# A change to a kernel

A Trainium2 kernel in raw Bass. Each change is traced through the code before it is run; then its result is given, and at the end why.

## The inputs

From the reference program:

~~~python
kernel_name = 'mk_macaron_d1_jaxref_r8_c5fa5e'
_drawn_inputs = setup_inputs
def setup_inputs(seed: int=0):
    np.random.seed(seed)
    _w = jnp.asarray
    def _L0_attn_setup():
        import jax, jax.numpy as jnp
        import numpy as np
        import math
        T = 0.28
        EPS = 1e-06
        D_MODEL = 128
        N_HEADS = 16
        D_K = D_MODEL // N_HEADS
        def compute_radius(t, epsilon):
            raw = math.sqrt(4.0 * t * math.log(1.0 / epsilon))
            return max(int(math.ceil(raw * 2.0)), 1)
        RADIUS = compute_radius(T, EPS)
        WIN = RADIUS + 1
        key = jax.random.key(seed)
        ks = jax.random.split(key, 5)
        B, S = (2, 512)
        x = jax.random.normal(ks[0], (B, S, D_MODEL), dtype=jnp.float32)
        scale = 1.0 / math.sqrt(D_MODEL)
        Wq = jax.random.normal(ks[1], (D_MODEL, D_MODEL), dtype=jnp.float32) * scale
        Wk = jax.random.normal(ks[2], (D_MODEL, D_MODEL), dtype=jnp.float32) * scale
        Wv = jax.random.normal(ks[3], (D_MODEL, D_MODEL), dtype=jnp.float32) * scale
        Wo = jax.random.normal(ks[4], (D_MODEL, D_MODEL), dtype=jnp.float32) * scale
        return {'x': x, 'Wq': Wq, 'Wk': Wk, 'Wv': Wv, 'Wo': Wo}
    _L0_attn_in = _L0_attn_setup()
    def _L0_ffn_setup():
        import jax, jax.numpy as jnp
        import numpy as np
        D = 128
        H = 512
        E = 8
        K = 2
        B, S = (4, 256)
        key = jax.random.key(seed)
        ks = jax.random.split(key, 8)
        def lin(k, fan_in, shape):
            bound = 1.0 / np.sqrt(fan_in)
            return jax.random.uniform(k, shape, jnp.float32, -bound, bound)
        return {'x': jax.random.normal(ks[0], (B, S, D), jnp.float32), 'Wg': lin(ks[1], D, (D, E)), 'bg': lin(ks[2], D, (E,)), 'W1': lin(ks[3], D, (E, D, H)), 'b1': lin(ks[4], D, (E, H)), 'W2': lin(ks[5], H, (E, H, D)), 'b2': lin(ks[6], H, (E, D))}
    _L0_ffn_in = _L0_ffn_setup()
    _d = {'L0_attn_x': _L0_attn_in['x'], 'L0_attn_Wq': _L0_attn_in['Wq'], 'L0_attn_Wk': _L0_attn_in['Wk'], 'L0_attn_Wv': _L0_attn_in['Wv'], 'L0_attn_Wo': _L0_attn_in['Wo'], 'L0_ffn_Wg': _L0_ffn_in['Wg'], 'L0_ffn_bg': _L0_ffn_in['bg'], 'L0_ffn_W1': _L0_ffn_in['W1'], 'L0_ffn_b1': _L0_ffn_in['b1'], 'L0_ffn_W2': _L0_ffn_in['W2'], 'L0_ffn_b2': _L0_ffn_in['b2']}
    _x0 = _d['L0_attn_x']
    _d['L0_attn_x'] = jax.random.normal(jax.random.fold_in(jax.random.key(seed), 1), (32, 256, 128), dtype=_x0.dtype)
    del _x0
    return _d
def setup_inputs(seed=0):
    import zlib
    import numpy as np
    out = dict(_drawn_inputs(seed))
    spreads = {}
    factors = {'L0_ffn_bg': 4.247, 'L0_ffn_b1': 8.0, 'L0_ffn_b2': 6.171}
    for name, (base, spread) in spreads.items():
        noise = np.random.default_rng([zlib.crc32(name.encode()), seed]).standard_normal(out[name].shape)
        drawn = base * np.exp(spread * noise) if base else spread * noise
        out[name] = jnp.asarray(drawn.astype(out[name].dtype))
    for name, factor in factors.items():
        out[name] = (out[name] * factor).astype(out[name].dtype)
    return out
~~~

## The kernel

This version passes the check below. Parts that the changes do not touch are left out, as marked.

~~~python
from contextlib import ExitStack
import concourse.bass as bass
from concourse import mybir
F32 = mybir.dt.float32
F16 = mybir.dt.float16
BF16 = mybir.dt.bfloat16
I32 = mybir.dt.int32
U32 = mybir.dt.uint32
ALU = mybir.AluOpType
ACT = mybir.ActivationFunctionType
X = mybir.AxisListType.X
P = 128
D = 128
E = 8
H = 512
HC = H // P
# ... lines 17 to 24 left out
J = 16
C = 4
JC = J // C
CH = 8
JH = J // CH
# ... lines 30 to 36 stand in the diff
PARTS = ((0, 1), (2, 3))
LOADS = 4
# ... lines 39 to 73 stand in the diff
        next(streams[name], None)
    for stream in streams.values():
        for _ in stream:
            pass
class Steps:
    def __init__(self, eng, sem):
        self.eng, self.sem, self.n = eng, sem, 0
    def did(self, ins):
        ins.then_inc(self.sem, 1)
        self.n += 1
# ... lines 84 to 86 left out
class Tile:
    def __init__(self, f, p, at, first_of_part, first_in_map, n_tiles):
        self.p, self.at = p, at
# ... lines 90 to 96 stand in the diff
    G = N // (P * J)
    NP = len(PARTS)
    GROUP = P * J
    TILES = G * J
    HT = [(2 * GROUP * len(gs) - E) // SLOT_TILE + E for gs in PARTS]
    FIRST = [sum(HT[:p]) for p in range(NP)]
    IN_MAP = [sum(-(-n // LOADS) * LOADS for n in HT[:p]) for p in range(NP)]
    MAP = IN_MAP[-1] + -(-HT[-1] // LOADS) * LOADS
    NT = sum(HT)
    HT_MAX = max(HT)
    REGION = [GROUP * len(gs) + TAIL for gs in PARTS]
    SLOTS = [E * n + SPARE * SLOT_TILE for n in REGION]
    PART_OF = [p for p, gs in enumerate(PARTS) for g in gs]
# ... lines 110 to 118 stand in the diff
            return ctx.enter_context(nc.sbuf_tensor(name, shape, dt))
        def sem(name):
            return ctx.enter_context(nc.semaphore(name))
        def sems(name, n):
            return [sem(f"{name}{i}") for i in range(n)]
# ... lines 124 to 141 left out
        slots_all = sb("slots_all", [P, TILES * 2], U32)
        stats = sb("stats", [P, J // 2, 6], F32)
        rstd = sb("rstd", [P, 2, J], F32)
        var_eps = sb("var_eps", [P, 2, J], F32)
        std = sb("std", [P, 2, J], F32)
# ... lines 147 to 153 stand in the diff
        top = sb("top", [P, 2, J], F32)
        cand = sb("cand", [P, J * E], F32)
# ... lines 156 to 162 left out
        slot_base = sb("slot_base", [P, E], F32)
        slot_f = sb("slot_f", [P, J * 2], F32)
        y_in = sb("y_in", [P, J // 2, 2, D], F32)
# ... lines 166 to 173 left out
        y_sb = sb("y_sb", [P, 4, 2, D], F32)
        xsT = sb("xsT", [P, 4, 2, SLOT_TILE], F16)
        counts_i = sb("counts_i", [P, E], I32)
        n_tiles_i = sb("n_tiles_i", [P, E], I32)
        n_tiles = sb("n_tiles", [P, E], F32)
        earlier = sb("earlier", [P, (E + 1) * E], F32)
        plan_t = sb("plan_t", [P, (E + 1) * E], F32)
# ... lines 181 to 193 stand in the diff
        b2_again = score[:].rearrange("p j w h -> p (j w h)")[:, E * D:2 * E * D].bitcast(F16)[:, 0:E * D]
        b1_rows = score[:].rearrange("p j w h -> p (j w h)")[0:E * HC, 2 * E * D:2 * E * D + P]
        class PlanScratch:
            def __init__(self, p):
                e1, n, row = E + 1, HT[p], xn_flat[0:1, :]
                self.begun = row[:, 0:(e1 + 1) * n]
# ... lines 200 to 209 stand in the diff
        turn_bank = bank[4:6]
        logit_bank, rank_bank = bank[4], bank[5]
# ... lines 212 to 217 left out
        pool_step = sem("pool_step")
# ... lines 219 to 232 left out
        hi_ready = sem("hi_ready")
        hl_ready = sem("hl_ready")
# ... lines 235 to 244 stand in the diff
        keys_multiplied = sem("keys_multiplied")
        channels_added = sem("channels_added")
# ... lines 247 to 256 left out
        out_stored = sem("out_stored")
        xsT_loaded = sems("xsT_loaded", 4)
        h_done = sem("h_done")
        h_gelu = sem("h_gelu")
        h_hi = sem("h_hi")
# ... lines 262 to 273 stand in the diff
        def carry_waits(eng):
            eng.sem_inc(waits_carried)
        NORMS = [(1, 0)] + [step for g in range(G) for step in ([(1, g + 1)] if g + 1 < G else []) + [(0, g)]]
        ROUTES_BEFORE = list(range(G)) + [G + sum(kind == 0 for kind, _ in NORMS[:i]) for i in range(len(NORMS))]
# ... lines 278 to 288 left out
        def _(sp):
            sp.dma_start(x_sb[:, 0:J * D], x_v[0]).then_inc(x_loaded, DMA)
            for dst, src in ((wg_sb[:], Wg), (bg_bc[:], bg.rearrange("(o e) -> o e", o=1).to_broadcast([P, E])),
# ... lines 292 to 295 left out
                sp.dma_start(dst, src).then_inc(consts_loaded, DMA)
            for g in range(1, G):
                sp.wait_ge(x_loaded, g * DMA)
                sp.dma_start(x_sb[:, g * J * D:(g + 1) * J * D], x_v[g]).then_inc(x_loaded, DMA)
                if g == 1:
                    sp.dma_start(w_stage[:, 0:BLOCKS // 2].rearrange("p (e c) d -> p e (c d)", e=E),
# ... lines 302 to 315 stand in the diff
            def load_x(t):
# ... lines 317 to 363 stand in the diff
                               pattern=[[1, P]], channel_multiplier=-1).then_inc(pool_step, 1)
            pool.affine_select(out=window_mask[:].rearrange("p (j w) -> p j w", w=W),
                               in_=window_mask[:].rearrange("p (j w) -> p j w", w=W), compare_op=ALU.is_ge,
                               fill=LOW, base=-RADIUS, pattern=[[1, RADIUS], [1, W]],
                               channel_multiplier=0).then_inc(pool_step, 1)
            pool.affine_select(out=earlier[:].rearrange("o (e f) -> o e f", f=E),
                               in_=earlier[:].rearrange("o (e f) -> o e f", f=E), compare_op=ALU.is_gt,
                               fill=0.0, base=0, pattern=[[1, E + 1], [-1, E]],
                               channel_multiplier=0).then_inc(pool_step, 1)
            pool.iota(e_iota[:].rearrange("p (j e) -> p j e", e=E), [[0, J], [1, E]], base=0,
                      channel_multiplier=0, allow_small_or_imprecise_dtypes=True).then_inc(pool_step, 1)
            pool.iota(part_i[:], [[0, 1]], base=0, channel_multiplier=1).then_inc(pool_step, 1)
            for p in range(NP):
                pool.iota(region[:, p, :], [[REGION[p], E + 1]], base=0, channel_multiplier=0,
                          allow_small_or_imprecise_dtypes=True).then_inc(pool_step, 1)
            pool.iota(tile_no[:], [[1, HT_MAX]], base=0, channel_multiplier=0,
                      allow_small_or_imprecise_dtypes=True).then_inc(pool_step, 1)
            pool.memset(ones16[:], 1.0).then_inc(pool_step, 1)
            pool.memset(chosen[:], 0.0).then_inc(pool_step, 1)
            pool.memset(slot_base[:], 0.0).then_inc(pool_step, 1)
            pool.memset(xnT[:], 0.0).then_inc(pool_step, 1)
            pool.wait_ge(pool_step, POOL_STEPS)
# ... lines 386 to 425 stand in the diff
                    yield from scatter_rows(0, g)
# ... lines 427 to 437 stand in the diff
                act.wait_ge(var_ready, r + 1)
                act.activation(std[:, kind, :], var_eps[:, kind, :], ACT.Sqrt).then_inc(std_ready, 1)
                yield
# ... lines 441 to 447 stand in the diff
                        ins = act.activation(xn[:, j, :], xt_of[r][j], ACT.Identity,
                                             bias=shift[:, kind, j:j + 1], scale=rstd[:, kind, j:j + 1])
                    ins.then_inc(xn_ready, 1)
                    yield
            def copy_xnT(r):
                for c in range(C):
                    act.wait_ge(xn_turned, r * C + (c + 1))
# ... lines 455 to 466 stand in the diff
                act.activation(gate_exp[:], gate_exp[:], ACT.Exp).then_inc(gate_exped, 1)
                yield
            def copy_qkv(g):
                for k in range(KV):
# ... lines 471 to 474 left out
                    act.copy(qkv[:, k, lo:3 * D], turn_bank[k % 2][:, lo:3 * D]).then_inc(qkv_ready, 1)
                    if k % 2:
                        yield
            def exponentials(g, h):
                mine = score[:, h * J // 2:(h + 1) * J // 2]
                act.wait_ge(score_ready, g * 2 + (h + 1))
                act.activation(mine, mine, ACT.Exp, scale=SCORE_SCALE).then_inc(prob_ready, 1)
# ... lines 482 to 493 left out
            def round_weights(part):
                n = BLOCKS // 2
                act.wait_ge(w_loaded, 2 * DMA)
# ... lines 497 to 499 left out
            for g in range(G):
                for r in (norm_before_route(0, g), norm_before_attention(g), norm_before_route(1, g)):
                    xt_of[r] = [xt(g * J + j) for j in range(J)]
            def first_pass(g):
# ... lines 504 to 511 stand in the diff
                act.wait_ge(pool_step, POOL_STEPS)
                act.wait_ge(consts_loaded, N_CONSTS * DMA)
# ... lines 514 to 524 left out
                for kind, g in NORMS:
# ... lines 526 to 530 left out
                    else:
# ... lines 532 to 539 stand in the diff
                        act.wait_ge(plan_ready, t.n // NT * NP + t.p + 1)
                    if t.at % LOADS == 0:
                        of_these = experts_of(mybir.EngineType.Activation, t)
                    e = of_these[t.at % LOADS]
# ... lines 544 to 560 left out
        def _(pe):
            def norm(r, route_logits=False):
                for c in range(C):
                    pe.wait_ge(xn_ready, r * C + (c + 1))
                    if c >= 2:
                        pe.wait_ge(xnT_ready, r * C + (c - 1))
# ... lines 567 to 570 left out
                if route_logits:
                    pe.wait_ge(xnT_ready, (r + 1) * C)
# ... lines 573 to 587 left out
            def make_qkv(g):
                pe.wait_ge(xnT_ready, (norm_before_attention(g) + 1) * C)
# ... lines 590 to 666 left out
            def experts():
# ... lines 668 to 680 left out
                def down(t, e):
                    if t.n >= 1:
                        pe.wait_ge(y_ready, t.n)
                    for half in range(2):
                        mine = slice(half * P, (half + 1) * P)
                        for c in range(HC):
                            if half == 0 and c % 2 == 0:
                                pe.wait_ge(h_split, 2 * t.n + (c // 2 + 1))
                            at = (e * HC + (c + E * HC)) * (2 * D)
# ... lines 690 to 699 left out
                earlier_tile = None
                for t in ALL_TILES:
                    if t.begins_late:
                        yield from down(*earlier_tile)
                    if t.at == 0:
                        pe.wait_ge(plan_ready, t.n // NT * NP + t.p + 1)
# ... lines 706 to 711 left out
                    earlier_tile = (t, e)
# ... lines 713 to 715 left out
        def _(dve):
            st, at = Steps(dve, norm_step), Steps(dve, attend_step)
            def statistics(r, t0, kind):
                if r:
                    dve.wait_ge(norm_ready, r)
                carry_waits(dve)
# ... lines 722 to 728 left out
                dve.tensor_scalar(var_eps[:, kind, :], spread[:, :, 2], 1.0 / D, LN_EPS, ALU.mult, ALU.add).then_inc(var_ready, 1)
# ... lines 730 to 733 left out
                dve.scalar_tensor_tensor(out=shift[:, kind, :], in0=mean, scalar=-1.0,
                                         in1=rstd[:, kind, :], op0=ALU.mult, op1=ALU.mult).then_inc(norm_ready, 1)
                yield
            def per_e(ap):
# ... lines 738 to 748 stand in the diff
                base = region[:, p, 0:E] if g == PARTS[p][0] else slot_base[:]
                dve.wait_ge(logits_ready, q + 1)
                st.did(dve.tensor_tensor(per_e(logits[:]), per_e(logit_bank[:, 0:J * E]),
                                         bg_bc[:].rearrange("p (o e) -> p o e", o=1).to_broadcast([P, J, E]), ALU.add))
# ... lines 753 to 770 left out
                dve.tensor_tensor(per_e(chosen[:, 0:J * E]), onehot[:, :, 0, :], onehot[:, :, 1, :],
                                  ALU.add).then_inc(chosen_ready, 1)
                st.did(dve.tensor_tensor(gate_exp[:, :, 0:E], per_e(logits[:]), bc_e(top[:, 0, :]), ALU.subtract))
                st.settle()
                dve.tensor_tensor(gate_exp[:, :, E], top[:, 1, :], top[:, 0, :], ALU.subtract).then_inc(gate_diff, 1)
# ... lines 776 to 787 left out
                dve.tensor_copy(slots_all[:, g * (J * 2):(g + 1) * (J * 2)], slot_f[:]).then_inc(slots_ready, 1)
# ... lines 789 to 795 left out
                st.did(dve.tensor_scalar(mine2[:, :, 0], gate_inv[:], 0.5 / WS, None, ALU.mult))
                st.did(dve.scalar_tensor_tensor(out=mine2[:, :, 1], in0=gate_exp[:, :, E], scalar=0.5 / WS,
                                                in1=gate_inv[:], op0=ALU.mult, op1=ALU.mult))
# ... lines 799 to 805 stand in the diff
                            ins = dve.scalar_tensor_tensor(out=xt(g * J + j), in0=y_in[:, j % (J // 2), k, :],
                                                           scalar=gates[:, at:at + 1],
                                                           in1=xt(g * J + j), op0=ALU.mult, op1=ALU.add)
# ... lines 809 to 812 left out
                    ins.then_inc(combined, 1)
# ... lines 814 to 818 left out
            def attention(g):
                HJ = J // 2
                prod_of = (0, 1, 0, 1, 0, 1, 1, 0)
                def multiply_keys(c):
                    lo = c * JH
                    dve.wait_ge(qkv_ready, g * KV + (RADIUS + (c + 1) * JH))
                    if 2 <= c < 6:
                        dve.wait_ge(channels_added, g * C + (c - 1))
# ... lines 827 to 841 left out
                def take_scores(c):
                    n = JH * W
                    dve.wait_ge(channels_added, g * C + (c + 1))
                    dve.tensor_tensor(score[:, c * JH:(c + 1) * JH].rearrange("p j w h -> p (j w) h"),
                                      score_bank[c % 2][:, 0:n * HEADS].rearrange("p (n h) -> p n h", h=HEADS),
                                      window_mask[:, c * n:(c + 1) * n].rearrange("p (n o) -> p n o", o=1)
                                      .to_broadcast([P, n, HEADS]), ALU.add).then_inc(scores_taken, 1)
                    yield
                def subtract_max(h):
                    mine = score[:, h * HJ:(h + 1) * HJ]
                    if h == 0:
                        dve.wait_ge(scores_taken, (g + 1) * C)
# ... lines 854 to 931 left out
            def split_weights(part):
                n = BLOCKS // 2
                dve.wait_ge(w_rounded, 2)
                dve.scalar_tensor_tensor(out=w_hl[:, part * n:(part + 1) * n, 1, :], in0=w_stage[:, part * n:(part + 1) * n, :],
                                         scalar=WS, in1=w_hl[:, part * n:(part + 1) * n, 0, :],
                                         op0=ALU.mult, op1=ALU.subtract).then_inc(w_split, 1)
# ... lines 938 to 941 left out
            def plan(f, p):
# ... lines 943 to 950 stand in the diff
                did(dve.tensor_copy(n_tiles[:], n_tiles_i[:]))
# ... lines 952 to 965 left out
                did(dve.tensor_reduce(m.map_f[:, 0, :], m.mine_w.rearrange("o (e n) -> o n e", n=n), X, ALU.add))
                did(dve.scalar_tensor_tensor(out=tile_row[:, cols], in0=tile_no[:, 0:n], scalar=float(SLOT_TILE),
                                             in1=m.map_f[:, 0, :], op0=ALU.mult, op1=ALU.add))
# ... lines 969 to 985 stand in the diff
                st.settle()
# ... lines 987 to 989 left out
                dve.wait_ge(consts_loaded, N_CONSTS * DMA)
                dve.wait_ge(b2_rounded, 2)
                lo = slice(B2_LO, B2_LO + 1)
                dve.scalar_tensor_tensor(out=b2_hl[lo, :], in0=b2_stage[lo, :], scalar=WS, in1=b2_again[lo, :],
                                         op0=ALU.mult, op1=ALU.subtract).then_inc(w_split, 1)
                yield
# ... lines 996 to 1003 stand in the diff
                    yield from plan(0, p)
# ... lines 1005 to 1007 left out
                for kind, g in NORMS:
                    if kind == 1:
                        yield from combine(0, g)
                        dve.wait_ge(combined, (g + 1) * C)
                        yield from statistics(norm_before_attention(g), g * J, 1)
# ... lines 1013 to 1020 stand in the diff
                    yield from combine(1, g)
            def experts():
                def split_h(t, b):
                    u = 2 * t.n + b
                    dve.wait_ge(h_hi, u + 1)
                    dve.tensor_tensor(h_hl[:, t.par, 1, 2 * b:2 * b + 2, :], h_f[:, u % H_BANKS],
                                      h_hl[:, t.par, 0, 2 * b:2 * b + 2, :], ALU.subtract).then_inc(h_split, 1)
# ... lines 1028 to 1034 stand in the diff
                        take_y(ALL_TILES[t.n - 1])
                        yield
# ... lines 1037 to 1063 left out
~~~

## The check

Each version is built for the chip and then run in the instruction-level simulator with its race detector on. The run must end, and the outputs must be finite and agree with the reference within bounds. A version can fail by a data race, a semaphore race, a deadlock, NaN or inf, wrong values, a read of memory that it has not written, or a refusal by the build. The simulator fills memory that was never written with NaN and refuses most reads of bytes that still belong to an earlier tile.

## Change 1, to the kernel above

~~~diff
--- before.py
+++ after.py
@@ -30,7 +30,11 @@
 KV = J + RADIUS
 SLOT_TILE = 256
 SPARE = 8
-TAIL = 2 * SLOT_TILE
+TAIL = SLOT_TILE
+ROW = 288
+Q = 4
+JQ = J // Q
+IDS = 8
 Y_LAG = 2
 AHEAD = 3
 DMA = 16
@@ -39,35 +43,41 @@
 BURST = 4
 B2_LO = 32
 PE_ORDER = (
-    "nnnnnnnnnnnnnnnnnnneeeeeeennnneennnneeeeeeeeneeeeeeeeeeeenneeeeeeeeeeeeeeeeeeeeeeeeeeeeeeeeeeeeeeeeeenneeeennn"
-    "neeeeeeeeeneeeeeeeeeeeeeeeeeeeeeeeeeeeeeeeeeeeeeeeeeeeeeeeeeeeeeeeeeeeeeeeeeeeeeeeeeeeeeeeeeeeeeeeeeeeeeeeeeee"
-    "eeeeeeeeeeeeeeeeeeeeeeeeeeeeeeeeeeeeeeeeeeeeeeeeeeeeeeeeeeeeeennenneeneneeneeeneeneneeaaaaneneeaaaaneneeneenee"
-    "eeeeeeeaaaeeeeneeeeneeeeaaaaeeeeneeeeneaaeeeaaaaeaaaaeaaaeeeaaaaaaaeaaaeeeaaaaanenenenananananannnanaanannnann"
-    "nnaaanaaaaaaaaaaaaaaaaaaaaaaaaaaaaaaaaaaaannaannaannnnnnnnananananaannannannnnnaaaeaaaaeaeaeeaaaaeeaaaaeaaeeae"
-    "eeeeeeeeeaaaaannaannaananaaaaaaanaaanenenenaaaaaaneneeaaneneeneeeeeeeeeeeeennaannaennnnaaaaeeeeeeaeeeeaaneeeaa"
-    "aaaaeaeaaaeeeaaaaaaaeaeeeeaaaaaaaaaeaaeeaeeeeeeeeennenneennnneeeeeeeeeeeeneeeeeeeeeeeeeeeeeeeeeeeeeeeeeeeeeeee"
+    "nnnnnnnnnnnnnnnnnnneeeeeennenneennnneeeeeeeeneeeeeeeeeeeeeeeeeeeeeeeeeeeeeeeeeeeeeeeeeeeeeeeeeeeeeeeeeeeeeeeee"
+    "eeeeeeeeeeeeeeeeeeeeeeeeeeeeeeeeeeeeeeeeeeeeeeeeeennnnnnnneeneeeeeeeeeeeeeeeeeeeeeeeeeeeeeeeeeeeeeeeeeeeeeeeee"
+    "eeeeeeeeeeeeennnneeeenneeneeneeenenneenaaaaaaaaneneeneeeneeeenaaaneeeeneeeeaeeeeaaeeeeeeeeaneeeeeeeeeeeeeeeaan"
+    "aeneaaaaaaanaaanaaaaaaanaaaaaaaaaananananenananaanannnannnnaaeneeeeeeeeeeeeeeeeeeeeeaaaeeeeeeeeeeeeaeeeeaeeeea"
+    "eeeeaeeeaaeaaaeeaaeeaaaaaaaaaaaaaaaaaaaaaannaannaannnnnnnnaaaaaaaannnnnnaaannnnaaaannanaaaaaaaaaaaaaaaaaaaaaaa"
+    "aaaaaeaaeeeaaeeeeenneenneeneeneeeneeneeneeneenanananaaaaaneneeeeeenneenaaaneennnneeeaaaeneaeeeeeeeeeeeeeeeeaea"
+    "aeeaaaaaaaeaeeeeaaaaaaaaaeaaeeaaaaaaaaeaaaeeeeeeeeeennnneennnneeeeeeeeneeeeeeeeeeeeeeeeeeeeeeeeeeeeeeeeeeeeeee"
     "eeeeeeeeeeeeeeeeeeeeeeeeeeeeeeeeeeeeeeeeeeeeeeeeeeeeeeeeeeeeeeeeeeeeeeeeeeeeeeeeeeeeeeeeeeeeeeeeeeeeeeeeeeeeee"
     "eeeeeeeeeeeeeeeeeeeeeeeeeeeeeeeeeeeeeeeeeeeeeeeeeeeeeeeeeeeeeeeeeeeeeeeee"
 )
 DVE_ORDER = (
-    "nnnnnnnnnnnnnnnnnnnnnnnnnnneneeenneeneeeneeneneennneeeneeeeeeeeeeeeeeeeeeeeeeeeeeeeeeeeeeeeeenneeneeneeneneenn"
-    "eeneeeeeeeeeeeeeeeeeeeeeeeeeeeeeeeeeeeeeeeeeeeeeeeeeeeeeeeeeeeeeeeeeeeeeeneeeeeeeeeeeeneeeeeeeeeeeeneeeeeeeeee"
-    "eeneeneeneeeneeneeeeeneeeeeeaeaeenaaaaeenannaaaeaeaeenaeeaeeeaeaeeaeeeaeeeaeaaeeaeeeaaaeeeaaeaaaaeeaaeaaaaeeaa"
-    "eaaeeeaaaannanaaaannnannaannnnaaaaaaaaaaaaaaaaaaanaaaaaaannaaaaananaaannaaaaaanananaanananananannnnaaaaaaaeaaa"
-    "eenaaaeeeaaaneeneeeneeaaeeaanaaaaaaaaannaeeaeaaaaaeeaaaeaeeaeeaeeneeaaaaeeaaeaeanaeeaneennneeaaeaeaeananaaeeaa"
-    "eaaaaeeeeaaaeaaaeanneeeneeeeneeneeneeeneeeneneenneeeeneeeeeeeeeeeeeeeeeeeeeeeeeeeeeeeeeeeeeeeeeeeeeeeeeeeeneee"
-    "eeeeeeeeeneeeeeeeeeeeeneeeeeeeeeeeeneeeeeeeeeeeeneeeeeeeeeeeeneeeeeeeeeeeeneeeeeeeeeeeneeeeeeeeeeeeeeeeeeeeeee"
-    "ennnnnnnn"
+    "nnnnnnnnnnnnnnnnnnnnnnnnnnnnnneneeenneeneeeneeneneeneeeeeeeeeeeeeeeeeeeeeeeeeeeeeeeeeeeneeeeeeeeeeeeeeeeeeeeee"
+    "eeeeeeeeeeeeeeeeeeeeeeeeennnnnnnneeeneenneeeeeeeeeennneeeeeeeeeeeeeeeeeeeeneeeeneeeneeenenneennneeeneeeeenenne"
+    "eeaeeaaaaaaaaaeaeaeanaeeaaeaeeeaeeeeaaeeeaeeaeeeeaeeeeeeeeeeeaaeaaaaaaaaaaaaaaaaaaaanneeaaanaannannnaaneeeeaee"
+    "eaeeaeeaeeaneeeaaeeeaneeeaeeeaaeeeaeeaeeeaaaneeeeaaeeaeaaaaaaannaaannannaanaaannaaaaaaaaaaaanaaaaaannaaananann"
+    "naaaaaaaaaanaaaaaaannnnaannenneeaneeanneeeeeeeeeeeeaeaeeaaaaaaaaeeanaeaaaeeaeennaaneneneanneeaeeeaeeeeaeeeaeaa"
+    "eaeaaaaaeeeeaaaenanaaaaaeaaeeaanneeeneeenneeenneeeeneenneeeeeeeeeeeeeeeeeeeeeeeeeeeeeeeeeneeeeeeeeeeeeeeenneee"
+    "eeeeeeeeeeeeneeeeneeeneeeeeeeeeeeeeeeeeeeeeeeeeeeeeeeeeeeeeeneeeeeeeeeneeeneeeeeeneeeneeeeeeeeeeeeeeeeeeeeeeee"
+    "eeeeeeeeeeeeennnnnnnn"
 )
 ACT_ORDER = (
-    "nnnnnnnnnnnnnnnnnnnnnnnnnnnenennnnnnennnneeeeeeeneenennnneeeeeeeeeeeeeeeeeeeeeennenennneeeeeeneeeeeeeeeeeeeeee"
-    "eeeeeeeeeeeeeeeeeeeeeeeeeeeeeeeeeeeeeeeeeeeeeeeeeeeeeeeeeeeeenennnneeennnnenenenenenenenennenenenenaeeeennneee"
-    "eneenneenaaeaeeenaaeeaaeennnnnanannnnnnnnnnnnnnnnnnaaaaaaaannnnnnnaannnnnnnnnnnnnnnnnnnnnnnnnaneaaeaeeeaeaeeee"
-    "eennnnnnnannannanannnennennenenneeeeannnnnnennnneeeeaaaeeneeeaaeeeaaeaeaeenennnnnnennneeeneeeeeeneeeeeeeeeeeee"
-    "eeeeeeeeeeeeeeeeeeeeeeeeeeeeeeeeeeeeeeeeeeeeeeeeeeeeeeeeeeeeeeeeeeeeeeeeeeeeeeeeeeeeeeeeeeeeeee"
+    "nnnnnnnnnnnnnnnnnnnnnnnnnnnnnnnenennnnnnennnneeeeeeeneeeeeeeeeeeeeeeeeeeeeeeneeeeeeeeeeeeeeeeeeeeeeeeeeeeeeeen"
+    "eeennnnnnnnnnnneeeeeeeeeenneeeeeeeeeeeeeeeeeeeennnnnnnennenenenenenenennnenanennennnnneeneeneeeeeeeeanaeeeeeee"
+    "aenenanananaanannnnnnnnnnnnnnnnneeeeeeaeeeeneeeeneeeeeeeeaaeaneeeaaaannnnnnnaannnnnnnnnnnnannnnnnnnnnnnnaanaaa"
+    "naaneaaeeennnnnnnenneeenenenenenenennnnneannennnnnneneennneeeneeeeeeeaaaeeeeaanenaeaeaaeenennnnnnennnneeeeeene"
+    "eeeeeeeeeeeeeeeeeeeeeneeeeeeeeeeneeeeeeeeeeeeeeeeeeeeeeeeeeeeeeeeeeeeeeeeeeeeeeeeeeeeeeeeeeeeeeeeeeeeeeeeeeeee"
+    "e"
 )
 POOL_ORDER = (
-    "ssssssssggggggggggsggggsssggssssgggggggggggggggg"
+    "ssssssssyyysyyyyyyyyysyyyyyyyyyysyyyyysssssyyyyyssssssssyyyyyyyyyyyyyyyyyyyyyyyyyyyyyyyysyyyysysyyyysyysyyysss"
+    "ssssssssyyyyyyyyysyyyyysssssssyyyyyyyysyyyyyyyysyyyyssssssyyyyyyyyyyyyyyyyyyyyyyyyyyyyyyyyyyyyyyyyyyyy"
+)
+SP_ORDER = (
+    "tttttttttttttttttttttttttttttttttttttttttttttttyytttytytytytytytttttttttttttttttttttttyyyyyytyyttttttttttttttt"
+    "tttttttttttttttttttttttttttttttyytttyttttttttttttytttyyytttytytttyttttttyyyyyyyyyy"
 )
 def take_turns(order, **streams):
     for name in order:
@@ -90,7 +100,7 @@
         self.in_map = first_in_map[p] + at
         self.n = f * n_tiles + first_of_part[p] + at
         self.ring, self.par = self.n % 4, self.n % 2
-        self.begins_late = f > 0 and at == 0
+        self.begins_late = self.n > 0 and at == 0
 def macaron(nc, x, Wq, Wk, Wv, Wo, Wg, bg, W1, b1, W2, b2, out):
     B, S, _ = x.shape
     N = B * S
@@ -110,9 +120,10 @@
     LOW_SEQ = S // J
     MAX_GROUPS = max(len(gs) for gs in PARTS)
     ALL_TILES = [Tile(f, p, at, FIRST, IN_MAP, NT) for f in range(2) for p in range(NP) for at in range(HT[p])]
-    x_sorted = [nc.dram_tensor(f"x_sorted{p}", [SLOTS[p], 2 * D], F16, kind="Internal").ap() for p in range(NP)]
-    y_rows = [nc.dram_tensor(f"y_rows{p}", [HT[p] * SLOT_TILE, D], F32, kind="Internal").ap() for p in range(NP)]
+    x_sorted = [nc.dram_tensor(f"x_sorted{p}", [SLOTS[p], ROW], F16, kind="Internal").ap() for p in range(NP)]
+    y_pairs = nc.dram_tensor("y_pairs", [2 * N, D], F32, kind="Internal").ap()
     x_v = x.flatten_outer_dims().rearrange("(g p j) d -> g p (j d)", p=P, j=J)
+    y_v = y_pairs.rearrange("(g p r) d -> g p (r d)", p=P, r=2 * J)
     out_v = out.flatten_outer_dims().rearrange("(g p j) d -> g p (j d)", p=P, j=J)
     with ExitStack() as ctx:
         def sb(name, shape, dt):
@@ -147,7 +158,7 @@
         shift = sb("shift", [P, 2, J], F32)
         xn = sb("xn", [P, J, D], F32)
         xnT = sb("xnT", [P, J, D + 2], F32)
-        hl = sb("hl", [P, 2, J // 2, 2 * D], F16)
+        hl = sb("hl", [P, 2, JQ, 2, ROW], F16)
         o_sb = sb("o_sb", [P, 2, JH, D], F32)
         oT = sb("oT", [P, 2, JH, P], F32)
         logits = sb("logits", [P, J * E], F32)
@@ -181,13 +192,13 @@
         tile_start = sb("tile_start", [P, E + 1], F32)
         region = sb("region", [P, NP, E + 1], F32)
         row_off = sb("row_off", [P, E + 1], F32)
-        row_jump = sb("row_jump", [P, E], F32)
-        y_row = sb("y_row", [P, TILES * 2], U32)
+        row_ids = sb("row_ids", [P, TILES * 2], I32)
+        tile_ids = sb("tile_ids", [P, IDS, 2, 2], F16)
         tile_no = sb("tile_no", [1, HT_MAX], F32)
         tile_expert = sb("tile_expert", [1, MAP], I32)
         tile_row = sb("tile_row", [1, MAP], I32)
-        row_ends = sb("row_ends", [1, NP * E], I32)
-        no_rows = sb("no_rows", [P, TAIL // P * 2 * D], F16)
+        row_ends = sb("row_ends", [1, 2 * NP * E], I32)
+        no_rows = sb("no_rows", [P, TAIL // P, ROW], F16)
         xn_flat = xn[:].rearrange("p j d -> p (j d)")
         w_stage = qkv[:].rearrange("p s c -> p (s c)")[:, 0:BLOCKS * P].rearrange("p (n d) -> p n d", d=P)
         b2_stage = score[:].rearrange("p j w h -> p (j w h)")[:, 0:E * D]
@@ -200,10 +211,6 @@
                 self.mine = row[:, (e1 + 1) * n:(2 * e1 + 1) * n]
                 self.mine_w = row[:, (2 * e1 + 1) * n:(3 * e1 + 1) * n]
                 self.map_f = row[:, (3 * e1 + 1) * n:(3 * e1 + 3) * n].rearrange("o (k n) -> o k n", k=2)
-                pairs = len(PARTS[p]) * J * 2
-                self.jumps = [xn_flat[:, k * pairs * (E - 1):(k + 1) * pairs * (E - 1)]
-                              .rearrange("p (n e) -> p n e", e=E - 1) for k in range(2)]
-                self.y_row_f = xn_flat[:, 2 * pairs * (E - 1):2 * pairs * (E - 1) + pairs]
         bank = [ctx.enter_context(nc.psum_tensor(f"bank{i}", [P, 512], F32)) for i in range(8)]
         H_BANKS = 3
         y_bank = bank[3][:, 0:2 * D].rearrange("p (i d) -> p i d", i=2)
@@ -235,10 +242,9 @@
         slots_ready = sem("slots_ready")
         rows_scattered = sems("rows_scattered", 2)
         plan_ready = sem("plan_ready")
-        rows_ready = sem("rows_ready")
         ends_ready = sem("ends_ready")
         tails_cleared = sems("tails_cleared", NP)
-        y_gathered = sems("y_gathered", C)
+        y_loaded = sems("y_loaded", C)
         combined = sem("combined")
         qkv_done = sem("qkv_done")
         qkv_ready = sem("qkv_ready")
@@ -262,12 +268,13 @@
         h_split = sem("h_split")
         y_done = sem("y_done")
         y_ready = sem("y_ready")
-        y_stored = sems("y_stored", 4)
+        y_scattered = sems("y_scattered", 4)
+        ids_loaded = sems("ids_loaded", IDS)
         waits_carried = sem("waits_carried")
         norm_step = sem("norm_step")
         attend_step = sem("attend_step")
         N_CONSTS = 9
-        POOL_STEPS = 18 + NP
+        POOL_STEPS = 21 + NP
         SCATTERS = J * DMA
         def xt(t, n=1):
             return x_sb[:, t * D:(t + n) * D]
@@ -302,14 +309,15 @@
                                  W1.rearrange("e d h -> d e h")).then_inc(w_loaded, DMA)
                     sp.dma_start(w_stage[:, BLOCKS // 2:].rearrange("p (e c) d -> p e c d", e=E),
                                  W2.rearrange("e (c p) d -> p e c d", p=P)).then_inc(w_loaded, DMA)
-            def clear_tails(p):
-                sp.wait_ge(ends_ready, p + 1)
+            def clear_tails(f, p):
+                sp.wait_ge(ends_ready, f * NP + p + 1)
                 for e in range(E):
-                    row = sp.value_load(row_ends[0:1, p * E + e:p * E + e + 1], min_val=0, max_val=SLOTS[p] - TAIL)
-                    sp.dma_start(x_sorted[p][bass.ds(row, TAIL), :].rearrange("(p i) c -> p (i c)", p=P),
+                    at = (f * NP + p) * E + e
+                    row = sp.value_load(row_ends[0:1, at:at + 1], min_val=0, max_val=SLOTS[p] - TAIL)
+                    sp.dma_start(x_sorted[p][bass.ds(row, TAIL), :].rearrange("(p i) c -> p i c", p=P),
                                  no_rows[:]).then_inc(tails_cleared[p], DMA)
             def rows_sorted(f, p):
-                sp.wait_ge(tails_cleared[p], (1 + E) * DMA)
+                sp.wait_ge(tails_cleared[p], (1 + (f + 1) * E) * DMA)
                 sp.wait_ge(plan_ready, f * NP + p + 1)
                 for r in range(2):
                     sp.wait_ge(rows_scattered[r], (f * G + PARTS[p][-1] + 1) * SCATTERS)
@@ -317,47 +325,59 @@
                 row = sp.value_load(tile_row[0:1, t.in_map:t.in_map + 1], min_val=0, max_val=SLOTS[t.p] - SLOT_TILE)
                 if t.n >= 4:
                     sp.wait_ge(h_done, 2 * (t.n - 3))
-                sp.dma_start_transpose(out=xsT[:, t.ring], in_=x_sorted[t.p][bass.ds(row, SLOT_TILE), :]
+                sp.dma_start_transpose(out=xsT[:, t.ring], in_=x_sorted[t.p][bass.ds(row, SLOT_TILE), 0:2 * D]
                                        ).then_inc(xsT_loaded[t.ring], DMA)
-            def store_y(t):
-                sp.wait_ge(y_ready, t.n + 1)
-                sp.dma_start(y_rows[t.p][t.at * SLOT_TILE:(t.at + 1) * SLOT_TILE, :].rearrange("(i p) d -> p i d", i=2),
-                             y_sb[:, t.ring]).then_inc(y_stored[t.ring], DMA)
+                if t.n >= IDS:
+                    sp.wait_ge(y_scattered[t.ring], (t.n - IDS) // 4 * (2 * DMA) + 2 * DMA)
+                sp.dma_start(tile_ids[:, t.n % IDS], x_sorted[t.p][bass.ds(row, SLOT_TILE), 2 * D:2 * D + 2].rearrange("(i p) c -> p i c", i=2)
+                             ).then_inc(ids_loaded[t.n % IDS], DMA)
             sp.wait_ge(pool_step, POOL_STEPS)
             for p in range(NP):
-                sp.dma_start(x_sorted[p][E * REGION[p]:, :].rearrange("(n p i) c -> p n (i c)", p=P, i=TAIL // P),
-                             no_rows[:].rearrange("p (o c) -> p o c", o=1).to_broadcast([P, SPARE * SLOT_TILE // TAIL, TAIL // P * 2 * D])
-                             ).then_inc(tails_cleared[p], DMA)
-            stored = 0
-            for t in ALL_TILES:
-                if t.at == 0:
-                    if t.n < NT:
-                        clear_tails(t.p)
-                    if t.begins_late:
-                        for earlier_tile in ALL_TILES[stored:t.n]:
-                            store_y(earlier_tile)
-                        stored = t.n
-                    rows_sorted(t.n // NT, t.p)
-                load_x(t)
-                if t.n - stored >= Y_LAG + AHEAD:
-                    store_y(ALL_TILES[stored])
-                    stored += 1
-            for t in ALL_TILES[stored:]:
-                store_y(t)
-            for g in range(G):
-                sp.wait_ge(combined, (G + g + 1) * C)
-                sp.dma_start(out_v[g], xt(g * J, J)).then_inc(out_stored, DMA)
+                sp.dma_start(x_sorted[p][E * REGION[p]:, :].rearrange("(p n) c -> p n c", p=P),
+                             no_rows[:, 0:1, :].to_broadcast([P, SPARE * SLOT_TILE // P, ROW])).then_inc(tails_cleared[p], DMA)
+            def tiles():
+                for t in ALL_TILES:
+                    if t.at == 0:
+                        clear_tails(t.n // NT, t.p)
+                        rows_sorted(t.n // NT, t.p)
+                    load_x(t)
+                    yield
+            def load_y(f, g):
+                p = PART_OF[g]
+                if g == PARTS[p][0]:
+                    for s in range(4):
+                        sp.wait_ge(y_scattered[s], 2 * DMA * len(range(s, f * NT + FIRST[p] + HT[p], 4)))
+                for c in range(C):
+                    use = (f * G + g) * C + c
+                    if use >= 2:
+                        sp.wait_ge(combined, use - 1)
+                    sp.dma_start(y_in[:, c % 2 * JC:(c % 2 + 1) * JC].rearrange("p j k d -> p (j k d)"),
+                                 y_v[g][:, c * (2 * JC * D):(c + 1) * (2 * JC * D)]).then_inc(y_loaded[c], DMA)
+                    yield
+            def results():
+                for f in range(2):
+                    for g in range(G):
+                        yield from load_y(f, g)
+                        if f:
+                            sp.wait_ge(combined, (G + g + 1) * C)
+                            sp.dma_start(out_v[g], xt(g * J, J)).then_inc(out_stored, DMA)
+                            yield
+            take_turns(SP_ORDER, t=tiles(), y=results())
             sp.wait_ge(out_stored, G * DMA)
         @block.gpsimd
         def _(pool):
             pool.memset(no_rows[:], 0.0).then_inc(pool_step, 1)
+            pool.memset(hl[:], 0.0).then_inc(pool_step, 1)
             pool.memset(ident[:], 0.0).then_inc(pool_step, 1)
             pool.memset(before16[:], 1.0).then_inc(pool_step, 1)
             pool.memset(window_mask[:], 0.0).then_inc(pool_step, 1)
             pool.memset(earlier[:], 1.0).then_inc(pool_step, 1)
             pool.memset(b2_hl[:], 0.0).then_inc(pool_step, 1)
             pool.memset(ones_b2[:], 1.0).then_inc(pool_step, 1)
-            pool.wait_ge(pool_step, 7)
+            pool.iota(row_ids[:].rearrange("p (g r) -> p g r", g=G), [[2 * GROUP, G], [1, 2 * J]], base=0,
+                      channel_multiplier=2 * J).then_inc(pool_step, 1)
+            pool.wait_ge(pool_step, 9)
+            pool.memset(no_rows[:].bitcast(I32)[:, :, D:D + 1], 2 * N).then_inc(pool_step, 1)
             pool.affine_select(out=ident[:], in_=ident[:], compare_op=ALU.not_equal, fill=1.0, base=0,
                                pattern=[[-1, P]], channel_multiplier=1).then_inc(pool_step, 1)
             pool.affine_select(out=before16[:], in_=before16[:], compare_op=ALU.is_gt, fill=0.0, base=0,
@@ -386,40 +406,31 @@
             def scatter_rows(f, g):
                 q, p = f * G + g, PART_OF[g]
                 pool.wait_ge(slots_ready, q + 1)
-                for half in range(2):
-                    pool.wait_ge(hl_ready, 2 * q + half + 1)
+                for c in range(Q):
+                    pool.wait_ge(hl_ready, Q * q + c + 1)
                     carry_waits(pool)
-                    for i in range(J):
-                        at = g * (J * 2) + half * J + i
+                    for i in range(2 * JQ):
+                        at = g * (J * 2) + c * (2 * JQ) + i
                         pool.indirect_dma_start(
-                            out=x_sorted[PART_OF[g]],
+                            out=x_sorted[p],
                             out_offset=bass.IndirectOffsetOnAxis(ap=slots_all[:, at:at + 1], axis=0),
-                            in_=hl[:, half, i // 2, :], in_offset=None).then_inc(rows_scattered[half], DMA)
+                            in_=hl[:, c % 2, i // 2, i % 2, :], in_offset=None).then_inc(rows_scattered[c % 2], DMA)
                         if (f or p) and (i + 1) % BURST == 0:
-                            pool.wait_ge(rows_scattered[half], q * SCATTERS + (i + 1) * DMA)
+                            pool.wait_ge(rows_scattered[c % 2], q * SCATTERS + (c // 2 * (2 * JQ) + i + 1) * DMA)
                             carry_waits(pool)
-                    yield
-            def gather_y(f, g):
-                p = PART_OF[g]
-                if g == PARTS[p][0]:
-                    pool.wait_ge(rows_ready, f * NP + p + 1)
-                    for s in range(4):
-                        pool.wait_ge(y_stored[s], DMA * len(range(s, f * NT + FIRST[p] + HT[p], 4)))
-                for c in range(C):
-                    use = (f * G + g) * C + c
-                    if use >= 2:
-                        pool.wait_ge(combined, use - 1)
+                            if i + 1 < 2 * JQ:
+                                yield
+                    yield
+            def scatter_y():
+                for t in ALL_TILES:
+                    pool.wait_ge(ids_loaded[t.n % IDS], (t.n // IDS + 1) * DMA)
+                    pool.wait_ge(y_ready, t.n + 1)
                     carry_waits(pool)
-                    for j in range(c * JC, (c + 1) * JC):
-                        for k in range(2):
-                            at = g * (J * 2) + j * 2 + k
-                            pool.indirect_dma_start(
-                                out=y_in[:, j % (J // 2), k, :], out_offset=None, in_=y_rows[p],
-                                in_offset=bass.IndirectOffsetOnAxis(ap=y_row[:, at:at + 1], axis=0)
-                            ).then_inc(y_gathered[c], DMA)
-                        if (f == 0 or p + 1 < NP) and 2 * (j + 1) % BURST == 0:
-                            pool.wait_ge(y_gathered[c], ((f * G + g) * JC + j % JC + 1) * (2 * DMA))
-                            carry_waits(pool)
+                    for i in range(2):
+                        pool.indirect_dma_start(
+                            out=y_pairs, out_offset=bass.IndirectOffsetOnAxis(ap=tile_ids[:, t.n % IDS, i, :].bitcast(U32), axis=0),
+                            in_=y_sb[:, t.ring, i, :], in_offset=None, bounds_check=2 * N - 1, oob_is_err=False
+                        ).then_inc(y_scattered[t.ring], DMA)
                     yield
             def scatters():
                 for g in range(G):
@@ -427,11 +438,7 @@
                 for kind, g in NORMS:
                     if kind == 0:
                         yield from scatter_rows(1, g)
-            def gathers():
-                for f in range(2):
-                    for g in range(G):
-                        yield from gather_y(f, g)
-            take_turns(POOL_ORDER, s=scatters(), g=gathers())
+            take_turns(POOL_ORDER, s=scatters(), y=scatter_y())
         @block.scalar
         def _(act):
             def norm(r, kind):
@@ -441,7 +448,7 @@
                 if r >= 1:
                     act.wait_ge(xn_turned, r * C)
                 if r >= 1:
-                    act.wait_ge(hl_ready, 2 * ROUTES_BEFORE[r])
+                    act.wait_ge(hl_ready, Q * ROUTES_BEFORE[r])
                 act.wait_ge(norm_ready, r + 1)
                 for c in range(C):
                     for j in range(c * JC, (c + 1) * JC):
@@ -455,12 +462,13 @@
                     act.copy(xnT[:, c * JC:(c + 1) * JC, 1:1 + P],
                              turn_bank[c % 2][:].rearrange("p (j n) -> p j n", n=P)).then_inc(xnT_ready, 1)
                     yield
-            def copy_hi(r, q):
+            def copy_hi(r, q, quarters):
                 act.wait_ge(xn_ready, (r + 1) * C)
-                for half in range(2):
-                    if q:
-                        act.wait_ge(rows_scattered[half], q * SCATTERS)
-                    act.copy(hl[:, half, :, 0:D], xn[:, half * (J // 2):(half + 1) * (J // 2), :]).then_inc(hi_ready, 1)
+                for c in quarters:
+                    if q or c >= 2:
+                        act.wait_ge(rows_scattered[c % 2], q * SCATTERS + c // 2 * (2 * JQ * DMA))
+                    act.copy(hl[:, c % 2, :, :, 0:D], xn[:, c * JQ:(c + 1) * JQ, :].rearrange("p j (o d) -> p j o d", o=1)
+                             .to_broadcast([P, JQ, 2, D])).then_inc(hi_ready, 1)
                     yield
             def gate_exponentials(q):
                 act.wait_ge(gate_diff, q + 1)
@@ -504,8 +512,9 @@
                 r = norm_before_route(0, g)
                 yield from norm(r, 0)
                 yield from copy_xnT(r)
-                yield from copy_hi(r, g)
+                yield from copy_hi(r, g, (0, 1))
                 yield from gate_exponentials(g)
+                yield from copy_hi(r, g, (2, 3))
             def norms():
                 act.wait_ge(b1_turned, 1)
                 act.copy(b1_cols[:], rank_bank[:, 0:E * HC]).then_inc(b1_ready, 1)
@@ -532,8 +541,9 @@
                         r = norm_before_route(1, g)
                         yield from norm(r, 0)
                         yield from copy_xnT(r)
-                        yield from copy_hi(r, G + g)
+                        yield from copy_hi(r, G + g, (0, 1))
                         yield from gate_exponentials(G + g)
+                        yield from copy_hi(r, G + g, (2, 3))
             def experts():
                 for t in ALL_TILES:
                     if t.at == 0:
@@ -738,11 +748,15 @@
                 return ap.rearrange("p (j e) -> p j e", e=E)
             def bc_e(ap):
                 return ap.rearrange("p (j o) -> p j o", o=1).to_broadcast([P, J, E])
-            def low_halves(q):
-                for half in range(2):
-                    dve.wait_ge(hi_ready, 2 * q + half + 1)
-                    dve.tensor_tensor(hl[:, half, :, D:2 * D], xn[:, half * (J // 2):(half + 1) * (J // 2), :],
-                                      hl[:, half, :, 0:D], ALU.subtract).then_inc(hl_ready, 1)
+            def low_halves(q, quarters):
+                for c in quarters:
+                    dve.wait_ge(hi_ready, Q * q + c + 1)
+                    dve.tensor_tensor(hl[:, c % 2, :, :, D:2 * D],
+                                      xn[:, c * JQ:(c + 1) * JQ, :].rearrange("p j (o d) -> p j o d", o=1).to_broadcast([P, JQ, 2, D]),
+                                      hl[:, c % 2, :, :, 0:D], ALU.subtract)
+                    at_id = q % G * (J * 2) + c * (2 * JQ)
+                    dve.tensor_copy(hl[:, c % 2].bitcast(I32)[:, :, :, D:D + 1], row_ids[:, at_id:at_id + 2 * JQ]
+                                    .rearrange("p (j k o) -> p j k o", k=2, o=1)).then_inc(hl_ready, 1)
                     yield
             def route(f, g):
                 q, p = f * G + g, PART_OF[g]
@@ -799,7 +813,7 @@
                 yield
             def combine(f, g, chunks=range(C)):
                 for c in chunks:
-                    dve.wait_ge(y_gathered[c], (f * G + g + 1) * (2 * JC * DMA))
+                    dve.wait_ge(y_loaded[c], (f * G + g + 1) * DMA)
                     for k in range(2):
                         for j in range(c * JC, (c + 1) * JC):
                             at = g * (J * 2) + 2 * j + k
@@ -943,8 +957,8 @@
                 did, e1, n, m = planned, E + 1, HT[p], PlanScratch(p)
                 start, cols = region[:, p, :], slice(IN_MAP[p], IN_MAP[p] + n)
                 st.settle()
-                if f == 0:
-                    dve.tensor_copy(row_ends[:, p * E:(p + 1) * E], slot_base[0:1, :]).then_inc(ends_ready, 1)
+                ends = (f * NP + p) * E
+                dve.tensor_copy(row_ends[:, ends:ends + E], slot_base[0:1, :]).then_inc(ends_ready, 1)
                 did(dve.tensor_tensor(plan_t[:, 0:E], slot_base[:], start[:, 0:E], ALU.subtract))
                 did(dve.tensor_scalar(counts_i[:], plan_t[:, 0:E], float(SLOT_TILE - 1), None, ALU.add))
                 did(dve.tensor_scalar(n_tiles_i[:], counts_i[:], SLOT_TILE.bit_length() - 1, None, ALU.logical_shift_right))
@@ -969,17 +983,6 @@
                 did(dve.tensor_reduce(m.map_f[:, 1, :], m.begun[:, n:E * n].rearrange("o (e n) -> o n e", n=n), X, ALU.add))
                 dve.tensor_copy(tile_expert[:, cols], m.map_f[:, 1, :]).then_inc(plan_ready, 1)
                 yield
-                pairs = len(PARTS[p]) * J * 2
-                mine = slice(PARTS[p][0] * J * 2, PARTS[p][0] * J * 2 + pairs)
-                did(dve.tensor_tensor(row_jump[:], row_off[:, 1:], row_off[:, 0:E], ALU.subtract))
-                did(dve.tensor_tensor(m.jumps[0], slots_all[:, mine].rearrange("p (n o) -> p n o", o=1).to_broadcast([P, pairs, E - 1]),
-                                      start[:, 1:E].rearrange("p (o e) -> p o e", o=1).to_broadcast([P, pairs, E - 1]), ALU.is_ge))
-                did(dve.tensor_tensor(m.jumps[1], m.jumps[0], row_jump[:, 0:E - 1].rearrange("p (o e) -> p o e", o=1)
-                                      .to_broadcast([P, pairs, E - 1]), ALU.mult))
-                did(dve.tensor_reduce(m.y_row_f, m.jumps[1], X, ALU.add))
-                dve.scalar_tensor_tensor(out=y_row[:, mine], in0=slots_all[:, mine], scalar=row_off[:, 0:1], in1=m.y_row_f,
-                                         op0=ALU.subtract, op1=ALU.subtract).then_inc(rows_ready, 1)
-                yield
             def norms():
                 dve.wait_ge(pool_step, POOL_STEPS)
                 st.did(dve.tensor_scalar(part_i[:], part_i[:], LOW_SEQ - 1, None, ALU.bitwise_and))
@@ -996,8 +999,9 @@
                 def first_pass(g):
                     dve.wait_ge(x_loaded, (g + 1) * DMA)
                     yield from statistics(norm_before_route(0, g), g * J, 0)
-                    yield from low_halves(g)
+                    yield from low_halves(g, (0, 1))
                     yield from route(0, g)
+                    yield from low_halves(g, (2, 3))
                 for p, gs in enumerate(PARTS):
                     for g in gs:
                         yield from first_pass(g)
@@ -1013,8 +1017,9 @@
                     else:
                         dve.wait_ge(attn_added, (g + 1) * CH)
                         yield from statistics(norm_before_route(1, g), g * J, 0)
-                        yield from low_halves(G + g)
+                        yield from low_halves(G + g, (0, 1))
                         yield from route(1, g)
+                        yield from low_halves(G + g, (2, 3))
                         if g == PARTS[PART_OF[g]][-1]:
                             yield from plan(1, PART_OF[g])
                 for g in range(G):
@@ -1028,7 +1033,7 @@
                 def take_y(t):
                     dve.wait_ge(y_done, t.n + 1)
                     if t.n >= 4:
-                        dve.wait_ge(y_stored[t.ring], t.n // 4 * DMA)
+                        dve.wait_ge(y_scattered[t.ring], t.n // 4 * (2 * DMA))
                     dve.tensor_copy(y_sb[:, t.ring], y_bank).then_inc(y_ready, 1)
                 for t in ALL_TILES:
                     if t.begins_late:
~~~

### Trace

1. The diff, in order.
- Constants: `TAIL` 512 to 256; new `ROW` 288, `Q` 4, `JQ` 4, `IDS` 8.
- Issue-order strings: replaced for every engine, with a new `SP_ORDER`.
- `begins_late`: now true at each part's start except the very first (n=0).
- DRAM: `x_sorted` rows are 288 wide; `y_rows` becomes `y_pairs`.
- SBUF: `hl`, `row_ids`, `tile_ids`, `row_ends` and `no_rows` are reshaped or new; the jump scratch is removed.
- Semaphores: `y_loaded`, `y_scattered` and `ids_loaded` replace `rows_ready`, `y_gathered` and `y_stored`; `POOL_STEPS` gains 3.
- SP: tails are cleared in both passes, ids are loaded, y is loaded directly.
- Pool: quarter scatters, and a bounds-checked y scatter.
- ACT and DVE: quarters of `hl`, ids written, `route` between quarters 1 and 2; plan loses its y-row block.

2. Sizes. N=8192, G=4, GROUP=2048, HT=31+8=39, NT=78, giving 156 tiles. REGION=4096+256=4352, or 17 tiles. A final partial tile reads at most 255 rows past its end, and clearing covers 256. If one expert takes all 4096 rows, its clear ends exactly at 4352. SBUF per partition: `hl` 8192 to 9216, `no_rows` 2048 to 1152, `tile_ids` +64, `row_jump` -32, `row_ends` +64, a net +224 bytes before padding. Seven more semaphores.

3. Pool setup. Before `pool.wait_ge(pool_step, 9)` there are eight memsets and one iota, which is nine. Added steps are the hl memset, the iota and the no_rows id memset: three, matching 18 to 21. The wait orders the id memset after the zero memset. ACT and DVE wait for `POOL_STEPS`, so the `hl` memset precedes their writes, and padding columns 258..287 are initialised.

4. Is the id in the right bytes? `hl[:, c % 2].bitcast(I32)[:, :, :, D:D + 1]` is int32 word 128 of 144, which is f16 columns 256..257. The low half ends at column 255, so the writes are disjoint. The iota gives g*4096+p*32+r with r=2j+k; `y_v` uses `(g p r)` with r=32. For c=3, i=7 the slot column is g*32+31, j=15, k=1: the same r. Ids reach 16383, and the Trainium skill's VectorE page gives exact integers below 2^24. The tail id 16384 exceeds `bounds_check=2 * N - 1`, so padding is dropped. Every id has an f16 view below 0x7C00, so none looks like NaN.

5. Operand shapes. The subtraction has [P,4,2,128] operands, three free dims with a zero step on k for `xn`, and is legal as a 3-D pattern. The two-element f16 id slice bitcasts to one U32 per partition. The `y_sb` half i has rows i*128+p, and the ids use the same `(i p)`. All are SBUF or DRAM. The transpose source is 256 by 256 of f16 with a 576-byte pitch; the skill's stated conditions (2-byte dtype, multiple of 16, SBUF destination) hold, and it states no rule on source pitch.

6. Can quarter c overwrite rows still being scattered? ACT waits for `q * SCATTERS + c // 2 * 128`. Each parity receives 8 DMAs of 16 per quarter, 256 per q. q=0, c=2 waits for 128; q=3, c=0 for 768; q=7, c=3 for 1920. Each equals completion of all prior uses, and no later scatter can issue before `hl_ready`, so no later increment fills the count. DVE writes the id only after `hi_ready`, behind that same wait. `hl_ready` rides the second DVE instruction; the VectorE queue is strict FIFO and a DRAIN empties the pipe between unheld ops.

7. Does ACT/DVE/Pool cycle inside one group? Copies 0,1, then low halves 0,1, then route's `gate_diff`, then ACT's exponentials, then the rest of route and `slots_ready`, then scatters 0,1, then copies 2,3. ACT performs the exponentials before copy 2, so the chain runs forward.

8. Does plan scratch clobber `xn` early? DVE runs `low_halves(..., (2, 3))` before `plan`, after receiving `hi_ready` for quarter 3, so ACT's reads are done. PE's logits were awaited in route. The next ACT norm waits `norm_ready` from statistics behind plan, and `Q * ROUTES_BEFORE[r]` for the low halves.

9. Ids ring. Tile 8 waits `y_scattered[0]` >= 0+32: tile 0's two DMAs. Tile 155 waits 147//4*32+32=1184, covering tile 147. Tile n-4 cannot scatter until `take_y` saw tile n-8 land, so the sum is unambiguous. `ids_loaded` has one DMA per use, and Pool has waited for it before the next. `take_y` waits t.n//4*32 before reusing its ring slot.

10. y loads. For f=0, part 0, ring s waits 32*len(range(s,39,4)): 320, 320, 320, 288. Could part 1 tiles fill these counts? Their y_sb reuse first requires the previous scatter in the ring, so no. `y_in` has two halves; use 2 waits combined>=1, use 31 waits 30. `y_loaded[c]` gains 16 per group, matching DVE's wait.

11. DRAM reuse between passes. Pass-1 scatters for part 0 follow combine(0,0), hence all 39 y scatters, hence all id loads and x transposes and the pass-0 tail clears. `y_pairs` rows of part 0 are rewritten only after plan(1,0), behind both combines. Part 1 writes beside part 0's reads name rows 8192 and up against rows below 8192. Tail clears and current scatters use disjoint rows; the f=1 wait (1+16)*16=272 counts spare plus two sets of eight.

12. Do the order strings hang? Pool: scatter steps number 8 for f=0 part 0, then 8 per group, 56 in all. Its string has 24 s after 32 y, within the 39 tiles available before part 1's rows exist. The next s falls after 63 y, past the 39 required. The 40th s is reached at about 77 y, within 78; the 41st after about 86, past 78; the last at about 111, within 117. SP starts y after roughly 47 tiles, past 39, and tiles 39 to 46 do not need y. The other strings depend partly on omitted yields in PE, ACT and DVE.

13. `begins_late` at part starts: PE issues `down` for the previous tile and DVE takes its y before the next plan wait, so part 0's final y does not depend on part 1. DVE's ordinary lag lines are left out; the printed edits use the same flag.

14. Weighing. No fault was followed to an end. The riskiest new access is the reuse of `tile_ids` and `x_sorted` ids by pass 1, closed by `y_scattered` and the combine chain. What remains is issue order in omitted lines and acceptance of the pitched transpose. The forecast is a pass.

Verdict before the run: it passes the check (chance of passing: 85 in 100).

### Result

The version passed the check. It also gave the right result on a Trainium2 chip.

## Why change 1 passed

A near version deadlocked:

~~~text
DeadlockException: Deadlock detected!
simulate(): machine quiescent with 34 timeline(s) still parked — deadlock:
  core 0 I-13571: parked on SemWait { wait: SyncWait { sync_type: semaphore, id: 112, ant_name: Some("xn_ready"), wait_mode: sem_ge_imm, wait_value: Some(17), wait_reg: None }, receive_overhead_ns: 29 }
  core 0 I-40760: parked on SemWait { wait: SyncWait { sync_type: semaphore, id: 129, ant_name: Some("y_loaded0"), wait_mode: sem_ge_imm, wait_value: Some(16), wait_reg: None }, receive_overhead_ns: 7 }
[cut]
~~~

From that version to this one (the hunks that bear on the fault; 2 others are left out):

~~~diff
--- before.py
+++ after.py
@@ -43,9 +43,41 @@
 BURST = 4
 B2_LO = 32
-PE_ORDER = ""
-DVE_ORDER = ""
-ACT_ORDER = ""
-POOL_ORDER = ""
-SP_ORDER = ""
+PE_ORDER = (
+    "nnnnnnnnnnnnnnnnnnneeeeeennenneennnneeeeeeeeneeeeeeeeeeeeeeeeeeeeeeeeeeeeeeeeeeeeeeeeeeeeeeeeeeeeeeeeeeeeeeeee"
+    "eeeeeeeeeeeeeeeeeeeeeeeeeeeeeeeeeeeeeeeeeeeeeeeeeennnnnnnneeneeeeeeeeeeeeeeeeeeeeeeeeeeeeeeeeeeeeeeeeeeeeeeeee"
+    "eeeeeeeeeeeeennnneeeenneeneeneeenenneenaaaaaaaaneneeneeeneeeenaaaneeeeneeeeaeeeeaaeeeeeeeeaneeeeeeeeeeeeeeeaan"
+    "aeneaaaaaaanaaanaaaaaaanaaaaaaaaaananananenananaanannnannnnaaeneeeeeeeeeeeeeeeeeeeeeaaaeeeeeeeeeeeeaeeeeaeeeea"
+    "eeeeaeeeaaeaaaeeaaeeaaaaaaaaaaaaaaaaaaaaaannaannaannnnnnnnaaaaaaaannnnnnaaannnnaaaannanaaaaaaaaaaaaaaaaaaaaaaa"
+    "aaaaaeaaeeeaaeeeeenneenneeneeneeeneeneeneeneenanananaaaaaneneeeeeenneenaaaneennnneeeaaaeneaeeeeeeeeeeeeeeeeaea"
+    "aeeaaaaaaaeaeeeeaaaaaaaaaeaaeeaaaaaaaaeaaaeeeeeeeeeennnneennnneeeeeeeeneeeeeeeeeeeeeeeeeeeeeeeeeeeeeeeeeeeeeee"
+    "eeeeeeeeeeeeeeeeeeeeeeeeeeeeeeeeeeeeeeeeeeeeeeeeeeeeeeeeeeeeeeeeeeeeeeeeeeeeeeeeeeeeeeeeeeeeeeeeeeeeeeeeeeeeee"
+    "eeeeeeeeeeeeeeeeeeeeeeeeeeeeeeeeeeeeeeeeeeeeeeeeeeeeeeeeeeeeeeeeeeeeeeeee"
+)
+DVE_ORDER = (
+    "nnnnnnnnnnnnnnnnnnnnnnnnnnnnnneneeenneeneeeneeneneeneeeeeeeeeeeeeeeeeeeeeeeeeeeeeeeeeeeneeeeeeeeeeeeeeeeeeeeee"
+    "eeeeeeeeeeeeeeeeeeeeeeeeennnnnnnneeeneenneeeeeeeeeennneeeeeeeeeeeeeeeeeeeeneeeeneeeneeenenneennneeeneeeeenenne"
+    "eeaeeaaaaaaaaaeaeaeanaeeaaeaeeeaeeeeaaeeeaeeaeeeeaeeeeeeeeeeeaaeaaaaaaaaaaaaaaaaaaaanneeaaanaannannnaaneeeeaee"
+    "eaeeaeeaeeaneeeaaeeeaneeeaeeeaaeeeaeeaeeeaaaneeeeaaeeaeaaaaaaannaaannannaanaaannaaaaaaaaaaaanaaaaaannaaananann"
+    "naaaaaaaaaanaaaaaaannnnaannenneeaneeanneeeeeeeeeeeeaeaeeaaaaaaaaeeanaeaaaeeaeennaaneneneanneeaeeeaeeeeaeeeaeaa"
+    "eaeaaaaaeeeeaaaenanaaaaaeaaeeaanneeeneeenneeenneeeeneenneeeeeeeeeeeeeeeeeeeeeeeeeeeeeeeeeneeeeeeeeeeeeeeenneee"
+    "eeeeeeeeeeeeneeeeneeeneeeeeeeeeeeeeeeeeeeeeeeeeeeeeeeeeeeeeeneeeeeeeeeneeeneeeeeeneeeneeeeeeeeeeeeeeeeeeeeeeee"
+    "eeeeeeeeeeeeennnnnnnn"
+)
+ACT_ORDER = (
+    "nnnnnnnnnnnnnnnnnnnnnnnnnnnnnnnenennnnnnennnneeeeeeeneeeeeeeeeeeeeeeeeeeeeeeneeeeeeeeeeeeeeeeeeeeeeeeeeeeeeeen"
+    "eeennnnnnnnnnnneeeeeeeeeenneeeeeeeeeeeeeeeeeeeennnnnnnennenenenenenenennnenanennennnnneeneeneeeeeeeeanaeeeeeee"
+    "aenenanananaanannnnnnnnnnnnnnnnneeeeeeaeeeeneeeeneeeeeeeeaaeaneeeaaaannnnnnnaannnnnnnnnnnnannnnnnnnnnnnnaanaaa"
+    "naaneaaeeennnnnnnenneeenenenenenenennnnneannennnnnneneennneeeneeeeeeeaaaeeeeaanenaeaeaaeenennnnnnennnneeeeeene"
+    "eeeeeeeeeeeeeeeeeeeeeneeeeeeeeeeneeeeeeeeeeeeeeeeeeeeeeeeeeeeeeeeeeeeeeeeeeeeeeeeeeeeeeeeeeeeeeeeeeeeeeeeeeeee"
+    "e"
+)
+POOL_ORDER = (
+    "ssssssssyyysyyyyyyyyysyyyyyyyyyysyyyyysssssyyyyyssssssssyyyyyyyyyyyyyyyyyyyyyyyyyyyyyyyysyyyysysyyyysyysyyysss"
+    "ssssssssyyyyyyyyysyyyyysssssssyyyyyyyysyyyyyyyysyyyyssssssyyyyyyyyyyyyyyyyyyyyyyyyyyyyyyyyyyyyyyyyyyyy"
+)
+SP_ORDER = (
+    "tttttttttttttttttttttttttttttttttttttttttttttttyytttytytytytytytttttttttttttttttttttttyyyyyytyyttttttttttttttt"
+    "tttttttttttttttttttttttttttttttyytttyttttttttttttytttyyytttytytttyttttttyyyyyyyyyy"
+)
 def take_turns(order, **streams):
     for name in order:
~~~

The easiest place to break was issue order. Each engine interleaves generators, and the leftover loop runs one stream to its end before the next.

The near version had all five strings empty. In it SP runs `tiles()` before `results()`, and tile 4 waits `h_done` >= 2. PE's experts supply that, but PE (norms likely its first stream) is parked on `xn_ready` >= 17, which is r=4, c=0, the first attention norm. That norm needs DVE's statistics, behind `combine(0, 0)`, which waits `y_loaded0` >= 16. Only SP's `load_y` raises it. The cycle closes. Pool's empty string likewise puts every pass-1 scatter before the first y scatter.

The strings break this. `SP_ORDER` places its first y after about 47 t, past part 0's 39 tiles, so `load_y` no longer waits behind every tile. In `POOL_ORDER` the 25th s comes after 64 y, past part 0's 39. The 33rd s starts pass-1 group 1. By `NORMS`, (1, 2) precedes (0, 1), so it needs `combine(0, 2)` and thus all 78 y scatters. Exactly 78 y precede it. The 79th y needs pass-1 part 0's rows, and 40 s precede it. Both bounds are met with no slack.

The rule comes from the code: a stream may not be issued ahead of work on the same engine that its own wait depends on. Two other hunks differ as well and are not shown, but the reported waits follow from the empty strings alone.

The trace in hindsight. Step 12 came nearest, since it tested the strings, but it missed the tight bound. False words in step 12: "The next s falls after 63 y" (64); "The 40th s is reached at about 77 y, within 78" (78, and the 33rd s already needs all 78, so 77 would have hung); "after about 86" (87); "at about 111" (112).

Step 6 leans on the DRAIN; the skill calls it no data-visibility fence. Its words "a DRAIN empties the pipe between unheld ops" are false as well: the skill says that a next op that is not held starts earlier. The run and the chip result settle that `hl_ready` on the second write sufficed here.

Steps 12 and 13 rested on left-out yields of PE, ACT and DVE; the pass settles those orders. It also settles the pitched transpose source left open in step 5.

To carry over. When a change edits issue-order strings or stream contents, find for each blocking step the count of the other stream it needs, through the order of `NORMS` as well as the direct wait, and count the string exactly against both bounds.
